# A change to a kernel

A Trainium2 kernel in Tile for eight cores. Each change is traced through the code before it is run; then its result is given, and at the end why.

## The inputs

From the reference program:

~~~python
kernel_name = 'mk_seq_preln_d1_jaxref_r2_cea20f'
~~~

The reference program's inputs, by name, type and shape, before any split over the cores:

~~~text
L0_attn_x: bfloat16 [4, 2048, 512]
L0_attn_ocr_context: bfloat16 [4, 1024, 512]
L0_attn_Wq: bfloat16 [512, 512]
L0_attn_bq: bfloat16 [512]
L0_attn_Wk: bfloat16 [512, 512]
L0_attn_bk: bfloat16 [512]
L0_attn_Wv: bfloat16 [512, 512]
L0_attn_bv: bfloat16 [512]
L0_attn_Wo: bfloat16 [512, 512]
L0_attn_bo: bfloat16 [512]
L0_attn_ocr_bias: bfloat16 [512]
L0_ffn_weight: bfloat16 [512, 512]
L0_ffn_bias: bfloat16 [512]
~~~

## The kernel

This version passes the check below.

~~~python
import math
import ml_dtypes
import numpy as np
import concourse.bass as bass
from concourse import mybir
BF = mybir.dt.bfloat16
F32 = mybir.dt.float32
I32 = mybir.dt.int32
AF = mybir.ActivationFunctionType
ALU = mybir.AluOpType
AX = mybir.AxisListType
PSUM = bass.MemoryType.PSUM
D = 512
SCALE = 1.0 / math.sqrt(32.0)
BAND = 0.1
EPS = 1e-5
def input_shard_spec():
    return {}
def _band_table():
    m = np.ones((128, 132), np.float32)
    for k in range(128):
        m[k, k:k + 5] = math.exp(BAND)
    return m.astype(ml_dtypes.bfloat16)
def _edge_table():
    t = np.ones((8, 128, 4), np.float32)
    e = math.exp(BAND)
    for r in range(8):
        if r % 2 == 0:
            t[r, 0, 0] = t[r, 0, 1] = t[r, 1, 1] = e
        else:
            t[r, 126, 2] = t[r, 127, 2] = t[r, 127, 3] = e
    return t.reshape(1024, 4).astype(ml_dtypes.bfloat16)
def kernel(tc, ins, outs):
    nc = tc.nc
    out = outs[0][:].flatten_outer_dims()
    xf = ins["L0_attn_x"][:].flatten_outer_dims()
    pid = nc.partition_id()
    ident_d = nc.inline_tensor(np.eye(128, dtype=ml_dtypes.bfloat16), name="ident_c")
    band_d = nc.inline_tensor(_band_table(), name="band_c")
    edge_d = nc.inline_tensor(_edge_table(), name="edge_c")
    from contextlib import ExitStack
    with ExitStack() as st:
        cp = st.enter_context(tc.tile_pool(name="const", bufs=1))
        big = st.enter_context(tc.tile_pool(name="big", bufs=1))
        wk = st.enter_context(tc.tile_pool(name="work", bufs=2))
        ep = st.enter_context(tc.tile_pool(name="exp", bufs=3))
        sps = st.enter_context(tc.tile_pool(name="sps", bufs=2, space=PSUM))
        ops = st.enter_context(tc.tile_pool(name="ops", bufs=1, space=PSUM))
        mps = st.enter_context(tc.tile_pool(name="mps", bufs=2, space=PSUM))
        ident = cp.tile([128, 128], BF, name="ident")
        nc.gpsimd.dma_start(out=ident[:], in_=ident_d[:, :])
        other = (pid // 2) * 2048 + (1 - pid % 2) * 1024
        xt = []
        def load_x(t):
            x_t = big.tile([128, D], BF, name=f"x{t}")
            off = pid * 1024 + t * 128 if t < 8 else other + (t - 8) * 128
            nc.sync.dma_start(out=x_t[:], in_=xf[bass.ds(off, 128), :])
            xt.append(x_t)
        wrow = {}
        def load_w(nm, a):
            w = wk.tile([128, D], BF, name="wraw", bufs=12)
            src = ins["L0_ffn_weight" if nm == "f" else f"L0_attn_W{nm}"]
            nc.gpsimd.dma_start(out=w[:], in_=src[a * 128:(a + 1) * 128, :])
            wrow[nm, a] = w
        for nm in "kqv":
            load_w(nm, 0)
        for t in range(16):
            load_x(t)
        def col(nm, key):
            b = cp.tile([128, 4], BF, name=nm)
            nc.gpsimd.dma_start(out=b[:], in_=ins[key][:].rearrange("(g p) -> p g", p=128))
            return b
        def rowb(nm, key):
            b = cp.tile([128, D], BF, name=nm)
            nc.gpsimd.dma_start(out=b[:], in_=ins[key][:].partition_broadcast(128))
            return b
        bq = col("bq", "L0_attn_bq")
        ob = col("ob", "L0_attn_ocr_bias")
        bk = col("bk", "L0_attn_bk")
        bv = rowb("bv", "L0_attn_bv")
        bo = rowb("bo", "L0_attn_bo")
        fb = rowb("fb", "L0_ffn_bias")
        band = cp.tile([128, 132], BF, name="band")
        nc.gpsimd.dma_start(out=band[:], in_=band_d[:, :])
        edge = cp.tile([128, 4], BF, name="edge")
        nc.gpsimd.dma_start(out=edge[:], in_=edge_d[bass.ds(pid * 128, 128), :])
        for nm in "kqvof":
            for a in range(4):
                if (nm, a) not in wrow:
                    load_w(nm, a)
        ones = cp.tile([128, 32], BF, name="ones")
        nc.vector.memset(ones[:], 1.0)
        mhalf = cp.tile([128, 1], F32, name="mhalf")
        nc.vector.memset(mhalf[:], -0.5)
        bqf = cp.tile([128, 4], F32, name="bqf")
        nc.vector.tensor_tensor(bqf[:], bq[:], ob[:], op=ALU.add)
        bkf = cp.tile([128, 4], F32, name="bkf")
        nc.vector.tensor_copy(bkf[:], bk[:])
        WT = {nm: big.tile([128, 4, D], BF, name=f"WT{nm}") for nm in "kqvof"}
        hT = big.tile([128, 4, 2048], BF, name="hT")
        KT = big.tile([128, 4, 2048], BF, name="KT")
        QT = big.tile([128, 4, 1024], BF, name="QT")
        V = big.tile([128, 16, D], BF, name="V")
        OT = big.tile([128, 4, 1024], BF, name="OT")
        def transpose4(src, dst, eng):
            ps = mps.tile([128, 4, 128], BF, name="tps", tag="m")
            for i in range(4):
                nc.tensor.transpose(ps[:, i, :], src[:, i * 128:(i + 1) * 128], ident[:])
            if eng == "a":
                nc.scalar.copy(dst, ps[:])
            else:
                nc.vector.tensor_copy(dst, ps[:])
        def wt_block(nm, a, eng="v", src=None):
            transpose4(wrow[nm, a] if src is None else src, WT[nm][:, :, a * 128:(a + 1) * 128], eng)
        def stats(src, tag):
            s6 = wk.tile([128, 6], F32, name="s6" + tag)
            nc.vector.bn_stats(s6[:], src)
            mv = wk.tile([128, 2], F32, name="mv" + tag)
            nc.vector.bn_aggr(mv[:], s6[:])
            ve = wk.tile([128, 1], F32, name="ve" + tag)
            nc.vector.tensor_scalar(ve[:], mv[:, 1:2], EPS, None, op0=ALU.add)
            rs = wk.tile([128, 1], F32, name="rs" + tag)
            nc.gpsimd.tensor_tensor(rs[:], ve[:], mhalf[:], op=ALU.pow)
            return mv, rs
        def ln_tile(t, eng="v"):
            mv, rs = stats(xt[t][:], "a")
            h = wk.tile([128, D], BF, name="h", bufs=3)
            nc.vector.tensor_scalar(h[:], xt[t][:], mv[:, 0:1], rs[:], op0=ALU.subtract, op1=ALU.mult)
            transpose4(h, hT[:, :, t * 128:(t + 1) * 128], eng)
        def proj_T(nm, g, b, dst, bias):
            ps = mps.tile([128, 512], F32, name="pps", tag="m")
            for i in range(4):
                nc.tensor.matmul(ps[:], WT[nm][:, i, g * 128:(g + 1) * 128], hT[:, i, b * 512:(b + 1) * 512],
                                 start=(i == 0), stop=(i == 3))
            nc.vector.tensor_scalar(dst[:, g, b * 512:(b + 1) * 512], ps[:], bias[:, g:g + 1], None, op0=ALU.add)
        def proj_V(g, b):
            ps = mps.tile([128, 4, 128], F32, name="vps", tag="m")
            for tt in range(4):
                t = b * 4 + tt
                for i in range(4):
                    nc.tensor.matmul(ps[:, tt, :], hT[:, i, t * 128:(t + 1) * 128], WT["v"][:, i, g * 128:(g + 1) * 128],
                                     start=(i == 0), stop=(i == 3))
            nc.vector.tensor_tensor(V[:, b * 4:(b + 1) * 4, g * 128:(g + 1) * 128], ps[:],
                                    bv[:, g * 128:(g + 1) * 128].unsqueeze(1).to_broadcast([128, 4, 128]), op=ALU.add)
        def attn_kt(c, g, kt, O, Dn):
            E = ep.tile([128, 4, 512], BF, name="E")
            for hp in range(2):
                S = sps.tile([128, 2, 512], F32, name="S")
                for j in range(2):
                    hh = hp * 2 + j
                    nc.tensor.matmul(S[:, j, :], KT[32 * hh:32 * hh + 32, g, kt * 128:(kt + 1) * 128],
                                     QT[32 * hh:32 * hh + 32, g, c * 512:(c + 1) * 512], start=True, stop=True)
                nc.scalar.activation(E[:, hp * 2:hp * 2 + 2, :], S[:], AF.Exp, scale=SCALE)
            if kt < 8:
                lo = max(kt * 128 - 2, c * 512)
                hi = min(kt * 128 + 130, c * 512 + 512)
                if lo < hi:
                    o = lo - (kt * 128 - 2)
                    sl = E[:, :, lo - c * 512:hi - c * 512]
                    nc.vector.tensor_tensor(sl, sl, band[:, o:o + hi - lo].unsqueeze(1).to_broadcast([128, 4, hi - lo]),
                                            op=ALU.mult)
            if kt == 8 and c == 1:
                sl = E[:, :, 510:512]
                nc.vector.tensor_tensor(sl, sl, edge[:, 0:2].unsqueeze(1).to_broadcast([128, 4, 2]), op=ALU.mult)
            if kt == 15 and c == 0:
                sl = E[:, :, 0:2]
                nc.vector.tensor_tensor(sl, sl, edge[:, 2:4].unsqueeze(1).to_broadcast([128, 4, 2]), op=ALU.mult)
            for hh in range(4):
                nc.tensor.matmul(O[32 * hh:32 * hh + 32, :], V[:, kt, g * 128 + hh * 32:g * 128 + hh * 32 + 32], E[:, hh, :],
                                 start=(kt == 0), stop=(kt == 15))
            for hh in range(4):
                nc.tensor.matmul(Dn[32 * hh:32 * hh + 32, :], ones[:], E[:, hh, :], start=(kt == 0), stop=(kt == 15))
        def attn_fin(c, g, O, Dn):
            rc = wk.tile([128, 512], F32, name="rc")
            nc.vector.reciprocal(rc[:], Dn[:])
            nc.vector.tensor_tensor(OT[:, g, c * 512:(c + 1) * 512], O[:], rc[:], op=ALU.mult)
        def quant(src, dst, tag):
            s3 = src.rearrange("p (b k) -> p b k", k=32)
            am = wk.tile([128, 16], F32, name="am" + tag)
            nc.vector.tensor_reduce(am[:], s3, axis=AX.X, op=ALU.max, apply_absolute_value=True)
            sc = wk.tile([128, 16], F32, name="sc" + tag)
            nc.vector.tensor_scalar(sc[:], am[:], 1.0 / 7.5, 1e-30, op0=ALU.mult, op1=ALU.max)
            inv = wk.tile([128, 16], F32, name="inv" + tag)
            nc.vector.reciprocal(inv[:], sc[:])
            y = wk.tile([128, 16, 32], F32, name="y" + tag)
            nc.vector.tensor_tensor(y[:], s3, inv[:].unsqueeze(2).to_broadcast([128, 16, 32]), op=ALU.mult)
            m = wk.tile([128, 16, 32], F32, name="m" + tag)
            nc.vector.tensor_scalar(m[:].bitcast(I32), y[:].bitcast(I32), 0x7F800000, None, op0=ALU.bitwise_and)
            nc.vector.tensor_scalar(m[:], m[:], 1.0, 1.5 * 2.0 ** 20, op0=ALU.max, op1=ALU.mult)
            nc.vector.tensor_tensor(y[:], y[:], m[:], op=ALU.add)
            nc.vector.tensor_tensor(y[:], y[:], m[:], op=ALU.subtract)
            nc.vector.tensor_tensor(dst.rearrange("p (b k) -> p b k", k=32), y[:],
                                    sc[:].unsqueeze(2).to_broadcast([128, 16, 32]), op=ALU.mult)
        def ffn_tile(t, ob_t):
            A = mps.tile([128, 512], F32, name="aps", tag="m")
            for g in range(4):
                nc.tensor.matmul(A[:], OT[:, g, t * 128:(t + 1) * 128], WT["o"][:, g, :], start=(g == 0), stop=(g == 3))
            xb = wk.tile([128, D], F32, name="xb")
            nc.gpsimd.tensor_tensor(xb[:], xt[t][:], bo[:], op=ALU.add)
            x1 = wk.tile([128, D], F32, name="x1")
            nc.vector.tensor_tensor(x1[:], A[:], xb[:], op=ALU.add)
            mv, rs = stats(x1[:], "f")
            h2 = wk.tile([128, D], F32, name="h2")
            nc.vector.tensor_scalar(h2[:], x1[:], mv[:, 0:1], rs[:], op0=ALU.subtract, op1=ALU.mult)
            x1b = wk.tile([128, D], F32, name="x1b")
            nc.gpsimd.tensor_tensor(x1b[:], x1[:], fb[:], op=ALU.add)
            xd = wk.tile([128, D], BF, name="xd")
            quant(h2[:], xd[:], "f")
            xdT = wk.tile([128, 4, 128], BF, name="xdT")
            transpose4(xd, xdT[:], "v")
            F = mps.tile([128, 512], F32, name="fps", tag="m")
            for i in range(4):
                nc.tensor.matmul(F[:], xdT[:, i, :], WT["f"][:, i, :], start=(i == 0), stop=(i == 3))
            nc.vector.tensor_tensor(ob_t[:], F[:], x1b[:], op=ALU.add)
        wt_block("k", 0, "a")
        wt_block("q", 0, "a")
        wt_block("v", 0, "a")
        for t in range(4):
            ln_tile(t, "a" if t % 2 else "v")
        gp = st.enter_context(tc.tile_pool(name="gather", bufs=2))
        ov = out.rearrange("(r t p) f -> p r t f", r=8, p=128)
        def send_tile(t):
            mine = gp.tile([128, D], BF, name="mine")
            ffn_tile(t, mine)
            every = gp.tile([128, 8, D], BF, name="every")
            with tc.collective(replica_groups=[list(range(8))], shared_outs=[every[:]], sems=1) as cc:
                (recv,) = cc.sems
                inc = cc.remote_dma_broadcast_einops(every[:], mine[:], remote_sem=recv, repeat="R p f -> S p R f")
                cc.wait_inc(recv, inc, acquire=[every[:]])
            nc.sync.dma_start(out=ov[:, :, t, :], in_=every[:])
        for c in range(2):
            for g in range(4):
                O = ops.tile([128, 512], F32, name="O")
                Dn = ops.tile([128, 512], F32, name="Dn")
                if c == 0:
                    proj_T("q", g, 0, QT, bqf)
                for b in range(4):
                    if c == 0 and g == 0 and b > 0:
                        for t in range(4 * b, 4 * b + 4):
                            ln_tile(t)
                    if c == 0:
                        proj_T("k", g, b, KT, bkf)
                        proj_V(g, b)
                    for kt in range(4 * b, 4 * b + 4):
                        attn_kt(c, g, kt, O, Dn)
                if c == 0:
                    proj_T("q", g, 1, QT, bqf)
                    if g < 3:
                        for nm in "kqv":
                            wt_block(nm, g + 1)
                    wt_block("o", g)
                    wd = wk.tile([128, D], BF, name="wd")
                    quant(wrow["f", g][:], wd[:], "w")
                    wt_block("f", g, src=wd)
                attn_fin(c, g, O, Dn)
            for tt in range(4):
                send_tile(c * 4 + tt)
~~~

## The check

Each version is built for the chip and then run in the instruction-level simulator with its race detector on. The run must end, and the outputs must be finite and agree with the reference within bounds. A version can fail by a data race, a semaphore race, a deadlock, NaN or inf, wrong values, a read of memory that it has not written, or a refusal by the build. The simulator fills memory that was never written with NaN and refuses most reads of bytes that still belong to an earlier tile. Tile gives a tile its slot at its first write; tiles of one tag take their slots in the order in which the code first writes them, while other ready work may be reordered; a deadlock over slots is found when the kernel is built.

## Change 1, to the kernel above

~~~diff
--- before.py
+++ after.py
@@ -1,4 +1,6 @@
 import math
+from collections import deque
+from contextlib import ExitStack
 import ml_dtypes
 import numpy as np
 import concourse.bass as bass
@@ -35,223 +37,394 @@
     out = outs[0][:].flatten_outer_dims()
     xf = ins["L0_attn_x"][:].flatten_outer_dims()
     pid = nc.partition_id()
+    other = (pid // 2) * 2048 + (1 - pid % 2) * 1024
     ident_d = nc.inline_tensor(np.eye(128, dtype=ml_dtypes.bfloat16), name="ident_c")
     band_d = nc.inline_tensor(_band_table(), name="band_c")
     edge_d = nc.inline_tensor(_edge_table(), name="edge_c")
-    from contextlib import ExitStack
+    ENG = mybir.EngineType
     with ExitStack() as st:
         cp = st.enter_context(tc.tile_pool(name="const", bufs=1))
         big = st.enter_context(tc.tile_pool(name="big", bufs=1))
         wk = st.enter_context(tc.tile_pool(name="work", bufs=2))
-        ep = st.enter_context(tc.tile_pool(name="exp", bufs=3))
-        sps = st.enter_context(tc.tile_pool(name="sps", bufs=2, space=PSUM))
+        ep = st.enter_context(tc.tile_pool(name="exp", bufs=4))
+        gp = st.enter_context(tc.tile_pool(name="gather", bufs=2))
+        sps = st.enter_context(tc.tile_pool(name="sps", bufs=3, space=PSUM))
         ops = st.enter_context(tc.tile_pool(name="ops", bufs=1, space=PSUM))
-        mps = st.enter_context(tc.tile_pool(name="mps", bufs=2, space=PSUM))
-        ident = cp.tile([128, 128], BF, name="ident")
-        nc.gpsimd.dma_start(out=ident[:], in_=ident_d[:, :])
-        other = (pid // 2) * 2048 + (1 - pid % 2) * 1024
-        xt = []
+        mps = st.enter_context(tc.tile_pool(name="mps", bufs=1, space=PSUM))
+        xt = {}
         def load_x(t):
             x_t = big.tile([128, D], BF, name=f"x{t}")
             off = pid * 1024 + t * 128 if t < 8 else other + (t - 8) * 128
             nc.sync.dma_start(out=x_t[:], in_=xf[bass.ds(off, 128), :])
-            xt.append(x_t)
+            xt[t] = x_t
         wrow = {}
-        def load_w(nm, a):
-            w = wk.tile([128, D], BF, name="wraw", bufs=12)
+        def load_w(nm, a, eng):
+            w = wk.tile([128, D], BF, name="wraw", bufs=14)
             src = ins["L0_ffn_weight" if nm == "f" else f"L0_attn_W{nm}"]
-            nc.gpsimd.dma_start(out=w[:], in_=src[a * 128:(a + 1) * 128, :])
+            eng.dma_start(out=w[:], in_=src[a * 128:(a + 1) * 128, :])
             wrow[nm, a] = w
+        ident = cp.tile([128, 128], BF, name="ident")
+        nc.scalar.dma_start(out=ident[:], in_=ident_d[:, :])
         for nm in "kqv":
-            load_w(nm, 0)
-        for t in range(16):
+            load_w(nm, 0, nc.scalar)
+        for t in range(8):
             load_x(t)
         def col(nm, key):
             b = cp.tile([128, 4], BF, name=nm)
-            nc.gpsimd.dma_start(out=b[:], in_=ins[key][:].rearrange("(g p) -> p g", p=128))
+            nc.scalar.dma_start(out=b[:], in_=ins[key][:].rearrange("(g p) -> p g", p=128))
             return b
         def rowb(nm, key):
             b = cp.tile([128, D], BF, name=nm)
-            nc.gpsimd.dma_start(out=b[:], in_=ins[key][:].partition_broadcast(128))
+            nc.sync.dma_start(out=b[:], in_=ins[key][:].partition_broadcast(128))
             return b
         bq = col("bq", "L0_attn_bq")
         ob = col("ob", "L0_attn_ocr_bias")
         bk = col("bk", "L0_attn_bk")
         bv = rowb("bv", "L0_attn_bv")
+        band = cp.tile([128, 132], BF, name="band")
+        nc.sync.dma_start(out=band[:], in_=band_d[:, :])
+        edge = cp.tile([128, 4], BF, name="edge")
+        nc.sync.dma_start(out=edge[:], in_=edge_d[bass.ds(pid * 128, 128), :])
+        for t in range(8, 16):
+            load_x(t)
         bo = rowb("bo", "L0_attn_bo")
         fb = rowb("fb", "L0_ffn_bias")
-        band = cp.tile([128, 132], BF, name="band")
-        nc.gpsimd.dma_start(out=band[:], in_=band_d[:, :])
-        edge = cp.tile([128, 4], BF, name="edge")
-        nc.gpsimd.dma_start(out=edge[:], in_=edge_d[bass.ds(pid * 128, 128), :])
-        for nm in "kqvof":
+        for a in range(1, 4):
+            for nm in "kqv":
+                load_w(nm, a, nc.sync)
+        for nm in "of":
             for a in range(4):
-                if (nm, a) not in wrow:
-                    load_w(nm, a)
+                load_w(nm, a, nc.sync)
         ones = cp.tile([128, 32], BF, name="ones")
         nc.vector.memset(ones[:], 1.0)
         mhalf = cp.tile([128, 1], F32, name="mhalf")
         nc.vector.memset(mhalf[:], -0.5)
         bqf = cp.tile([128, 4], F32, name="bqf")
-        nc.vector.tensor_tensor(bqf[:], bq[:], ob[:], op=ALU.add)
         bkf = cp.tile([128, 4], F32, name="bkf")
-        nc.vector.tensor_copy(bkf[:], bk[:])
+        nc.gpsimd.tensor_tensor(bqf[:], bq[:], ob[:], op=ALU.add)
+        nc.gpsimd.tensor_copy(bkf[:], bk[:])
         WT = {nm: big.tile([128, 4, D], BF, name=f"WT{nm}") for nm in "kqvof"}
         hT = big.tile([128, 4, 2048], BF, name="hT")
         KT = big.tile([128, 4, 2048], BF, name="KT")
         QT = big.tile([128, 4, 1024], BF, name="QT")
         V = big.tile([128, 16, D], BF, name="V")
         OT = big.tile([128, 4, 1024], BF, name="OT")
-        def transpose4(src, dst, eng):
-            ps = mps.tile([128, 4, 128], BF, name="tps", tag="m")
+        acc = [big.tile([128, 512], F32, name=f"acc{c}") for c in range(4)]
+        def misc(shape, dt, pro=False):
+            if pro:
+                return sps.tile(shape, dt, name="pm", tag="S")
+            return mps.tile(shape, dt, name="mm", tag="m")
+        def copy(dst, src, eng):
+            (nc.scalar.copy if eng == "a" else nc.vector.tensor_copy)(dst, src)
+        def transpose4(src, dst, eng="v", pro=False):
+            ps = misc([128, 4, 128], BF, pro)
             for i in range(4):
                 nc.tensor.transpose(ps[:, i, :], src[:, i * 128:(i + 1) * 128], ident[:])
-            if eng == "a":
-                nc.scalar.copy(dst, ps[:])
-            else:
-                nc.vector.tensor_copy(dst, ps[:])
-        def wt_block(nm, a, eng="v", src=None):
-            transpose4(wrow[nm, a] if src is None else src, WT[nm][:, :, a * 128:(a + 1) * 128], eng)
-        def stats(src, tag):
-            s6 = wk.tile([128, 6], F32, name="s6" + tag)
+            copy(dst, ps[:], eng)
+        def wt_block(nm, a, eng="v", src=None, pro=False):
+            transpose4(wrow[nm, a] if src is None else src, WT[nm][:, :, a * 128:(a + 1) * 128], eng, pro)
+        def stats(src, tag, bufs=2):
+            s6 = wk.tile([128, 6], F32, name="s6" + tag, bufs=bufs)
             nc.vector.bn_stats(s6[:], src)
-            mv = wk.tile([128, 2], F32, name="mv" + tag)
+            mv = wk.tile([128, 2], F32, name="mv" + tag, bufs=bufs)
             nc.vector.bn_aggr(mv[:], s6[:])
-            ve = wk.tile([128, 1], F32, name="ve" + tag)
-            nc.vector.tensor_scalar(ve[:], mv[:, 1:2], EPS, None, op0=ALU.add)
-            rs = wk.tile([128, 1], F32, name="rs" + tag)
+            ve = wk.tile([128, 1], F32, name="ve" + tag, bufs=bufs)
+            nc.gpsimd.tensor_scalar(ve[:], mv[:, 1:2], EPS, None, op0=ALU.add)
+            rs = wk.tile([128, 1], F32, name="rs" + tag, bufs=bufs)
             nc.gpsimd.tensor_tensor(rs[:], ve[:], mhalf[:], op=ALU.pow)
             return mv, rs
-        def ln_tile(t, eng="v"):
-            mv, rs = stats(xt[t][:], "a")
+        ln = {}
+        def ln_a(t):
+            ln[t] = stats(xt[t][:], "a", bufs=4)
+        def ln_b(t, eng="v", pro=False):
+            mv, rs = ln.pop(t)
             h = wk.tile([128, D], BF, name="h", bufs=3)
             nc.vector.tensor_scalar(h[:], xt[t][:], mv[:, 0:1], rs[:], op0=ALU.subtract, op1=ALU.mult)
-            transpose4(h, hT[:, :, t * 128:(t + 1) * 128], eng)
-        def proj_T(nm, g, b, dst, bias):
-            ps = mps.tile([128, 512], F32, name="pps", tag="m")
-            for i in range(4):
-                nc.tensor.matmul(ps[:], WT[nm][:, i, g * 128:(g + 1) * 128], hT[:, i, b * 512:(b + 1) * 512],
+            transpose4(h, hT[:, :, t * 128:(t + 1) * 128], eng, pro)
+        cur = {}
+        def proj_T(nm, g, lo, n, part, pro=False, eng="v"):
+            dst, bias = (QT, bqf) if nm == "q" else (KT, bkf)
+            if part in (0, None):
+                cur[nm] = misc([128, 512], F32, pro)
+            ps = cur[nm]
+            for i in ((0, 1) if part == 0 else (2, 3) if part == 1 else range(4)):
+                nc.tensor.matmul(ps[:, :n], WT[nm][:, i, g * 128:(g + 1) * 128], hT[:, i, lo:lo + n],
                                  start=(i == 0), stop=(i == 3))
-            nc.vector.tensor_scalar(dst[:, g, b * 512:(b + 1) * 512], ps[:], bias[:, g:g + 1], None, op0=ALU.add)
-        def proj_V(g, b):
-            ps = mps.tile([128, 4, 128], F32, name="vps", tag="m")
-            for tt in range(4):
-                t = b * 4 + tt
+            if part != 0:
+                if eng == "a":
+                    nc.scalar.activation(dst[:, g, lo:lo + n], ps[:, :n], AF.Identity, bias=bias[:, g:g + 1])
+                else:
+                    nc.vector.tensor_scalar(dst[:, g, lo:lo + n], ps[:, :n], bias[:, g:g + 1], None, op0=ALU.add)
+        def proj_V(g, t0, n, part, pro=False):
+            if part in (0, None):
+                cur["v"] = misc([128, 4, 128], F32, pro)
+            ps = cur["v"]
+            rng = range(n) if part is None else range(n // 2) if part == 0 else range(n // 2, n)
+            for tt in rng:
                 for i in range(4):
-                    nc.tensor.matmul(ps[:, tt, :], hT[:, i, t * 128:(t + 1) * 128], WT["v"][:, i, g * 128:(g + 1) * 128],
-                                     start=(i == 0), stop=(i == 3))
-            nc.vector.tensor_tensor(V[:, b * 4:(b + 1) * 4, g * 128:(g + 1) * 128], ps[:],
-                                    bv[:, g * 128:(g + 1) * 128].unsqueeze(1).to_broadcast([128, 4, 128]), op=ALU.add)
-        def attn_kt(c, g, kt, O, Dn):
-            E = ep.tile([128, 4, 512], BF, name="E")
+                    nc.tensor.matmul(ps[:, tt, :], hT[:, i, (t0 + tt) * 128:(t0 + tt + 1) * 128],
+                                     WT["v"][:, i, g * 128:(g + 1) * 128], start=(i == 0), stop=(i == 3))
+            if part != 0:
+                nc.vector.tensor_tensor(V[:, t0:t0 + n, g * 128:(g + 1) * 128], ps[:, :n, :],
+                                        bv[:, g * 128:(g + 1) * 128].unsqueeze(1).to_broadcast([128, n, 128]), op=ALU.add)
+        Es, Ss = {}, {}
+        units = [(c, 0, kp, kp == 0, kp == 3, "A") for c in range(4) for kp in range(4)]
+        units += [(c, 0, kp, kp == 4, kp == 7, "B") for c in range(4) for kp in range(4, 8)]
+        units += [(c, 1, kp, kp == 0, kp == 7, "") for c in range(4) for kp in range(8)]
+        units += [(c, g, kp, kp == 0, kp == 7, "") for c in range(4) for g in (2, 3) for kp in range(8)]
+        NU = len(units)
+        def qk(u):
+            c, g, kp = units[u][:3]
             for hp in range(2):
-                S = sps.tile([128, 2, 512], F32, name="S")
-                for j in range(2):
-                    hh = hp * 2 + j
-                    nc.tensor.matmul(S[:, j, :], KT[32 * hh:32 * hh + 32, g, kt * 128:(kt + 1) * 128],
-                                     QT[32 * hh:32 * hh + 32, g, c * 512:(c + 1) * 512], start=True, stop=True)
-                nc.scalar.activation(E[:, hp * 2:hp * 2 + 2, :], S[:], AF.Exp, scale=SCALE)
-            if kt < 8:
-                lo = max(kt * 128 - 2, c * 512)
-                hi = min(kt * 128 + 130, c * 512 + 512)
-                if lo < hi:
+                S = sps.tile([128, 2, 2, 256], F32, name="S", tag="S")
+                Ss[u, hp] = S
+            for k in range(2):
+                for hh in range(4):
+                    nc.tensor.matmul(Ss[u, hh // 2][:, hh % 2, k, :],
+                                     KT[32 * hh:32 * hh + 32, g, (2 * kp + k) * 128:(2 * kp + k + 1) * 128],
+                                     QT[32 * hh:32 * hh + 32, g, c * 256:(c + 1) * 256], start=True, stop=True)
+        def exps(u):
+            E = ep.tile([128, 4, 2, 256], BF, name="E")
+            Es[u] = E
+            for hp in range(2):
+                nc.scalar.activation(E[:, hp * 2:hp * 2 + 2], Ss.pop((u, hp))[:], AF.Exp, scale=SCALE)
+        def bands(u):
+            c, g, kp = units[u][:3]
+            E = Es[u]
+            for k in range(2):
+                kt = 2 * kp + k
+                lo, hi = max(kt * 128 - 2, c * 256), min(kt * 128 + 130, c * 256 + 256)
+                todo = []
+                if kt < 8 and lo < hi:
                     o = lo - (kt * 128 - 2)
-                    sl = E[:, :, lo - c * 512:hi - c * 512]
-                    nc.vector.tensor_tensor(sl, sl, band[:, o:o + hi - lo].unsqueeze(1).to_broadcast([128, 4, hi - lo]),
-                                            op=ALU.mult)
-            if kt == 8 and c == 1:
-                sl = E[:, :, 510:512]
-                nc.vector.tensor_tensor(sl, sl, edge[:, 0:2].unsqueeze(1).to_broadcast([128, 4, 2]), op=ALU.mult)
-            if kt == 15 and c == 0:
-                sl = E[:, :, 0:2]
-                nc.vector.tensor_tensor(sl, sl, edge[:, 2:4].unsqueeze(1).to_broadcast([128, 4, 2]), op=ALU.mult)
-            for hh in range(4):
-                nc.tensor.matmul(O[32 * hh:32 * hh + 32, :], V[:, kt, g * 128 + hh * 32:g * 128 + hh * 32 + 32], E[:, hh, :],
-                                 start=(kt == 0), stop=(kt == 15))
-            for hh in range(4):
-                nc.tensor.matmul(Dn[32 * hh:32 * hh + 32, :], ones[:], E[:, hh, :], start=(kt == 0), stop=(kt == 15))
-        def attn_fin(c, g, O, Dn):
-            rc = wk.tile([128, 512], F32, name="rc")
-            nc.vector.reciprocal(rc[:], Dn[:])
-            nc.vector.tensor_tensor(OT[:, g, c * 512:(c + 1) * 512], O[:], rc[:], op=ALU.mult)
+                    todo.append((lo - c * 256, hi - c * 256, band[:, o:o + hi - lo]))
+                if kt == 8 and c == 3:
+                    todo.append((254, 256, edge[:, 0:2]))
+                if kt == 15 and c == 0:
+                    todo.append((0, 2, edge[:, 2:4]))
+                for a, b, m in todo:
+                    sl = E[:, :, k, a:b]
+                    nc.vector.tensor_tensor(sl, sl, m.unsqueeze(1).to_broadcast([128, 4, b - a]), op=ALU.mult)
+        def pv(u):
+            c, g, kp, first, last, half = units[u]
+            E = Es.pop(u)
+            if first:
+                cur["o"] = ops.tile([128, 512], F32, name="O")
+            O = cur["o"]
+            for k in range(2):
+                kt = 2 * kp + k
+                for hh in range(4):
+                    nc.tensor.matmul(O[32 * hh:32 * hh + 32, 0:256], V[:, kt, g * 128 + hh * 32:g * 128 + hh * 32 + 32],
+                                     E[:, hh, k, :], start=(first and k == 0), stop=(last and k == 1), skip_group_check=True)
+                for hh in range(4):
+                    nc.tensor.matmul(O[32 * hh:32 * hh + 32, 256:512], ones[:], E[:, hh, k, :],
+                                     start=False, stop=(last and k == 1), skip_group_check=True)
+        dq = deque()
+        def fin(u):
+            c, g, kp, first, last, half = units[u]
+            if not last:
+                return
+            if half == "A":
+                nc.vector.tensor_copy(acc[c][:], cur["o"][:])
+                return
+            if half == "B":
+                od = acc[c]
+                nc.vector.tensor_tensor(od[:], od[:], cur["o"][:], op=ALU.add)
+            else:
+                od = wk.tile([128, 512], F32, name="od")
+                nc.vector.tensor_copy(od[:], cur["o"][:])
+            for q in range(2):
+                dq.append(lambda q=q: nc.vector.reciprocal(od[:, 256 + 128 * q:384 + 128 * q], od[:, 256 + 128 * q:384 + 128 * q]))
+            dq.append(lambda: nc.vector.tensor_tensor(OT[:, g, c * 256:(c + 1) * 256], od[:, 0:256], od[:, 256:512], op=ALU.mult))
         def quant(src, dst, tag):
             s3 = src.rearrange("p (b k) -> p b k", k=32)
             am = wk.tile([128, 16], F32, name="am" + tag)
+            sc = wk.tile([128, 16], F32, name="sc" + tag)
+            inv = wk.tile([128, 16], F32, name="inv" + tag)
+            y = wk.tile([128, 16, 32], F32, name="y" + tag)
+            m = wk.tile([128, 16, 32], F32, name="m" + tag)
             nc.vector.tensor_reduce(am[:], s3, axis=AX.X, op=ALU.max, apply_absolute_value=True)
-            sc = wk.tile([128, 16], F32, name="sc" + tag)
             nc.vector.tensor_scalar(sc[:], am[:], 1.0 / 7.5, 1e-30, op0=ALU.mult, op1=ALU.max)
-            inv = wk.tile([128, 16], F32, name="inv" + tag)
             nc.vector.reciprocal(inv[:], sc[:])
-            y = wk.tile([128, 16, 32], F32, name="y" + tag)
+            yield
             nc.vector.tensor_tensor(y[:], s3, inv[:].unsqueeze(2).to_broadcast([128, 16, 32]), op=ALU.mult)
-            m = wk.tile([128, 16, 32], F32, name="m" + tag)
             nc.vector.tensor_scalar(m[:].bitcast(I32), y[:].bitcast(I32), 0x7F800000, None, op0=ALU.bitwise_and)
+            yield
             nc.vector.tensor_scalar(m[:], m[:], 1.0, 1.5 * 2.0 ** 20, op0=ALU.max, op1=ALU.mult)
             nc.vector.tensor_tensor(y[:], y[:], m[:], op=ALU.add)
+            yield
             nc.vector.tensor_tensor(y[:], y[:], m[:], op=ALU.subtract)
             nc.vector.tensor_tensor(dst.rearrange("p (b k) -> p b k", k=32), y[:],
                                     sc[:].unsqueeze(2).to_broadcast([128, 16, 32]), op=ALU.mult)
-        def ffn_tile(t, ob_t):
-            A = mps.tile([128, 512], F32, name="aps", tag="m")
-            for g in range(4):
-                nc.tensor.matmul(A[:], OT[:, g, t * 128:(t + 1) * 128], WT["o"][:, g, :], start=(g == 0), stop=(g == 3))
-            xb = wk.tile([128, D], F32, name="xb")
-            nc.gpsimd.tensor_tensor(xb[:], xt[t][:], bo[:], op=ALU.add)
-            x1 = wk.tile([128, D], F32, name="x1")
-            nc.vector.tensor_tensor(x1[:], A[:], xb[:], op=ALU.add)
-            mv, rs = stats(x1[:], "f")
-            h2 = wk.tile([128, D], F32, name="h2")
-            nc.vector.tensor_scalar(h2[:], x1[:], mv[:, 0:1], rs[:], op0=ALU.subtract, op1=ALU.mult)
-            x1b = wk.tile([128, D], F32, name="x1b")
-            nc.gpsimd.tensor_tensor(x1b[:], x1[:], fb[:], op=ALU.add)
-            xd = wk.tile([128, D], BF, name="xd")
-            quant(h2[:], xd[:], "f")
-            xdT = wk.tile([128, 4, 128], BF, name="xdT")
-            transpose4(xd, xdT[:], "v")
-            F = mps.tile([128, 512], F32, name="fps", tag="m")
-            for i in range(4):
-                nc.tensor.matmul(F[:], xdT[:, i, :], WT["f"][:, i, :], start=(i == 0), stop=(i == 3))
-            nc.vector.tensor_tensor(ob_t[:], F[:], x1b[:], op=ALU.add)
-        wt_block("k", 0, "a")
-        wt_block("q", 0, "a")
-        wt_block("v", 0, "a")
-        for t in range(4):
-            ln_tile(t, "a" if t % 2 else "v")
-        gp = st.enter_context(tc.tile_pool(name="gather", bufs=2))
+            yield
         ov = out.rearrange("(r t p) f -> p r t f", r=8, p=128)
-        def send_tile(t):
-            mine = gp.tile([128, D], BF, name="mine")
-            ffn_tile(t, mine)
+        def send(t, mine):
             every = gp.tile([128, 8, D], BF, name="every")
             with tc.collective(replica_groups=[list(range(8))], shared_outs=[every[:]], sems=1) as cc:
                 (recv,) = cc.sems
                 inc = cc.remote_dma_broadcast_einops(every[:], mine[:], remote_sem=recv, repeat="R p f -> S p R f")
                 cc.wait_inc(recv, inc, acquire=[every[:]])
             nc.sync.dma_start(out=ov[:, :, t, :], in_=every[:])
-        for c in range(2):
+        def ffn(t, pro=False):
+            xb = wk.tile([128, D], F32, name="xb")
+            nc.gpsimd.tensor_tensor(xb[:], xt[t][:], bo[:], op=ALU.add)
+            A = misc([128, 512], F32, pro)
             for g in range(4):
-                O = ops.tile([128, 512], F32, name="O")
-                Dn = ops.tile([128, 512], F32, name="Dn")
-                if c == 0:
-                    proj_T("q", g, 0, QT, bqf)
+                nc.tensor.matmul(A[:], OT[:, g, t * 128:(t + 1) * 128], WT["o"][:, g, :], start=(g == 0), stop=(g == 3))
+                if g == 1:
+                    yield 526
+            x1 = wk.tile([128, D], F32, name="x1")
+            nc.vector.tensor_tensor(x1[:], A[:], xb[:], op=ALU.add)
+            mv, rs = stats(x1[:], "f")
+            x1b = wk.tile([128, D], F32, name="x1b")
+            nc.gpsimd.tensor_tensor(x1b[:], x1[:], fb[:], op=ALU.add)
+            yield 526
+            h2 = wk.tile([128, D], F32, name="h2")
+            nc.vector.tensor_scalar(h2[:], x1[:], mv[:, 0:1], rs[:], op0=ALU.subtract, op1=ALU.mult)
+            xd = wk.tile([128, D], BF, name="xd")
+            for _ in quant(h2[:], xd[:], "f"):
+                yield 0
+            xdT = wk.tile([128, 4, 128], BF, name="xdT")
+            transpose4(xd, xdT[:], "v", pro)
+            yield 264
+            F = misc([128, 512], F32, pro)
+            for i in range(4):
+                nc.tensor.matmul(F[:], xdT[:, i, :], WT["f"][:, i, :], start=(i == 0), stop=(i == 3))
+                if i == 1:
+                    yield 526
+            mine = gp.tile([128, D], BF, name="mine")
+            nc.vector.tensor_tensor(mine[:], F[:], x1b[:], op=ALU.add)
+            send(t, mine)
+            yield 526
+        def wf_block(a):
+            wd = wk.tile([128, D], BF, name="wd")
+            for _ in quant(wrow["f", a][:], wd[:], "f"):
+                yield 0
+            wt_block("f", a, src=wd)
+            yield 264
+        def chain(*gens):
+            for g_ in gens:
+                yield from g_
+        def one(fn, cost):
+            fn()
+            yield cost
+        def kv_fill(g, b):
+            proj_T("k", g, b * 512, 512, 0)
+            yield 526
+            proj_T("k", g, b * 512, 512, 1)
+            yield 526
+            proj_V(g, b * 4, 4, 0)
+            yield 528
+            proj_V(g, b * 4, 4, 1)
+            yield 528
+        def q_fill(g, b):
+            proj_T("q", g, b * 512, 512, 0)
+            yield 526
+            proj_T("q", g, b * 512, 512, 1)
+            yield 526
+        def w_fill(g):
+            for nm in "kqv":
+                wt_block(nm, g)
+                yield 264
+        def ln_fill(t0):
+            ln_a(t0)
+            yield 0
+            ln_a(t0 + 1)
+            yield 0
+            ln_b(t0)
+            yield 264
+            ln_b(t0 + 1)
+            yield 264
+        with tc.manual_schedule(engines={ENG.PE, ENG.Activation, ENG.DVE}):
+            wt_block("k", 0, "a", pro=True)
+            wt_block("q", 0, "a", pro=True)
+            for t in range(4):
+                ln_a(t)
+            for t in range(2):
+                ln_b(t, "a" if t % 2 else "v", pro=True)
+            wt_block("v", 0, "a", pro=True)
+            proj_T("q", 0, 0, 256, None, pro=True, eng="a")
+            proj_T("k", 0, 0, 256, None, pro=True)
+            qk(0)
+            proj_V(0, 0, 2, None)
+            fill = []
+            def own_rest():
+                for t in range(2, 8, 2):
+                    ln_b(t)
+                    ln_b(t + 1)
+                    if t < 6:
+                        ln_a(t + 2)
+                        ln_a(t + 3)
+                    proj_T("k", 0, t * 128, 256, None)
+                    proj_V(0, t, 2, None)
+                    yield 1000
+                    proj_T("q", 0, t * 128, 256, None)
+                    yield 526
+            fill.append((own_rest(), [1, 3, 2, 7, 3, 11]))
+            for t in range(8, 16, 2):
+                fill.append((ln_fill(t), 14))
+            for b in (2, 3):
+                fill.append((kv_fill(0, b), 15 + 2 * (b - 2)))
+            for g in (1, 2, 3):
+                d = {1: 31, 2: 63, 3: 71}[g]
+                fill.append((w_fill(g), d))
+                fill.append((q_fill(g, 0), d))
                 for b in range(4):
-                    if c == 0 and g == 0 and b > 0:
-                        for t in range(4 * b, 4 * b + 4):
-                            ln_tile(t)
-                    if c == 0:
-                        proj_T("k", g, b, KT, bkf)
-                        proj_V(g, b)
-                    for kt in range(4 * b, 4 * b + 4):
-                        attn_kt(c, g, kt, O, Dn)
-                if c == 0:
-                    proj_T("q", g, 1, QT, bqf)
-                    if g < 3:
-                        for nm in "kqv":
-                            wt_block(nm, g + 1)
-                    wt_block("o", g)
-                    wd = wk.tile([128, D], BF, name="wd")
-                    quant(wrow["f", g][:], wd[:], "w")
-                    wt_block("f", g, src=wd)
-                attn_fin(c, g, O, Dn)
-            for tt in range(4):
-                send_tile(c * 4 + tt)
+                    fill.append((kv_fill(g, b), d + 2 * b))
+                fill.append((q_fill(g, 1), d + 8))
+                if g > 1:
+                    for a in (2 * g - 4, 2 * g - 3):
+                        fill.append((wf_block(a), 80))
+            for a in range(4):
+                fill.append((one(lambda a=a: wt_block("o", a), 264), 79))
+            fq = deque(fill)
+            ready = {80: 0, 96: 1, 112: 2}
+            def run_fill(u):
+                spent = 0
+                while fq:
+                    gen, dl = fq[0]
+                    if isinstance(dl, list):
+                        if not dl:
+                            fq.popleft()
+                            continue
+                        if spent >= 500 and dl[0] > u + 1:
+                            return
+                        spent += max(next(gen), 130)
+                        dl.pop(0)
+                        continue
+                    if spent >= 500 and dl > u + 1:
+                        return
+                    v = next(gen, None)
+                    if v is None:
+                        fq.popleft()
+                        continue
+                    spent += max(v, 260)
+            for u in range(NU):
+                exps(u)
+                if u + 1 < NU:
+                    pass
+                if u in ready:
+                    c = ready[u] * 2
+                    fq.append((ffn(c), 999))
+                    fq.append((ffn(c + 1), 999))
+                if u + 1 < NU:
+                    qk(u + 1)
+                if u > 0:
+                    pv(u - 1)
+                    fin(u - 1)
+                if dq:
+                    dq.popleft()()
+                bands(u)
+                run_fill(u)
+            pv(NU - 1)
+            fin(NU - 1)
+            while fq:
+                run_fill(999)
+            while dq:
+                dq.popleft()()
+            ga, gb = ffn(6, True), ffn(7, True)
+            alive = [ga, gb]
+            while alive:
+                for g_ in list(alive):
+                    if next(g_, None) is None:
+                        alive.remove(g_)
~~~

### Trace

1. Hunks in order.
- Imports and `ENG`: no buffers.
- Pools: `exp` has 4 slots, `sps` 3, `mps` 1, `ops` 1; `gather` opens earlier.
- Loads: moved to the scalar and sync queues, reordered; `wraw` gets 14 slots.
- `bqf`, `bkf` and `ve` move to gpsimd.
- New `acc0..3`; `misc` puts PSUM tiles asked for with `pro=True` in tag `S`, the others in tag `m`.
- `proj_T`/`proj_V` take column ranges and halves.
- Attention becomes 128 `units` over 256 queries and two key tiles; `O` holds output and denominator in one bank.
- `fin` defers reciprocals and the `OT` write to `dq`.
- FFN, weights and projections become generators emptied by `run_fill`; PE, Activation and DVE go under `tc.manual_schedule`.

2. PSUM space. `S` is [128,2,2,256] F32, 4096 bytes, two banks; three slots take 6. `O` takes 1 and `m` takes 1. The total is 8 of 8 banks, which fits.

3. SBUF space. In KiB per partition: the x tiles 16, WT 20, hT 16, KT 16, QT 8, V 16, OT 8, acc 8, `every` and `mine` 18, `wraw` 14, seven F32 work tags 28, `xd`/`wd`/`xdT` 6, `h` 3, `E` 16, constants about 4, small statistics a few. That is near 200 against about 208 usable. The margin exceeds 5 KiB.

4. Can two groups in the one `O` bank spoil each other? For quadrant `hh`, the first matmul is `start=(first and k == 0)` on columns 0:256. The Trainium skill's PSUM page states that this clears the bits of the whole bank in the written quadrants. The denominator matmul has `start=False` on 256:512, finds clear bits and overwrites; k=1 adds to both. Each `hh` is its own quadrant, and all four starts precede the denominators. The accumulation is right.

5. Do different row tiles write one bank in `qk`? Index `[hh % 2, k]` of tile `hh // 2` gives each `hh` its own 2 KiB bank, and k=0 and k=1 in that bank share row tile `hh`. The second `start=True` clears bits, while the data of k=0 stays. Nothing accumulates there, so this closes.

6. Slots of `S`. Units u and u+1 want two each out of three. `exps(u)` is emitted before `qk(u + 1)` and is the only reader of the old pair, so the slots come free without a later instruction. Tag `m`, with one slot, is used by one generator at a time: `run_fill` works on `fq[0]` until it ends. The final pair `ga`, `gb` uses tag `S` with at most two live. No cycle is seen.

7. Loads and new operands. The first 14 `wraw` tiles reach `o,1`; the next six wait for k0, q0, v0, k1, q1, v1 to be transposed, none of which needs those later weights. The gpsimd operands are all SBUF. The scalar `Identity` takes PSUM input and an F32 [128,1] bias, which is legal.

8. Now who writes KT before each read? The prologue runs `ln_b` for t = 0 and 1 only, then `proj_T("k", 0, 0, 256, None, pro=True)`. So KT[:, 0, 0:256] is written and nothing beyond it. QT[:, 0, 0:256] is written too. `qk(0)` is unit (0,0,0): keys 0:256. It is covered.

9. Loop trip u = 0. The order in the body is `exps(0)`, then `qk(u + 1)`, then `bands(0)`, then `run_fill(0)`. `units[1]` is (0, 0, 1), so `qk(1)` reads `KT[32 * hh:32 * hh + 32, g, (2 * kp + k) * 128:(2 * kp + k + 1) * 128]`: g = 0, columns 256:384 and 384:512.

10. Which line writes columns 256:512 of group 0? Only `own_rest` at t = 2: `proj_T("k", 0, t * 128, 256, None)`. `own_rest` is a generator in `fill`; its body first runs at `next(gen)` inside `run_fill(0)`, after `qk(1)`. Even hT for tiles 2 and 3 is made there, by `ln_b(2)` and `ln_b(3)`. The deadline list `[1, 3, 2, 7, 3, 11]` makes the step run in trip 0, yet at the end of it.

11. Could scheduling repair the order? PE is in the `manual_schedule` set, and dependencies follow traced order: the later write of KT is made to wait for the earlier read, not the reverse. So `qk(1)` reads KT bytes nobody has written. KT has one slot in `big` and already owns it through the prologue write, so these bytes hold the simulator's NaN fill. The result would go into S, then `exps(1)`, then `O`.

12. Trip u = 1 repeats it. `qk(2)` wants keys 512:768, while `run_fill(1)` later takes the q step (526) and then, with deadline 2, the K step for t = 4. `qk(3)` at u = 2 likewise precedes the t = 6 step. By contrast, unit 16 (keys 1024:1280) is read at u = 15, and `kv_fill(0, 2)` with deadline 15 is finished by `run_fill(14)`; that one is covered.

13. `pv` lags by one unit: `pv(1)` is emitted at u = 2, after the V step of `run_fill(0)`. That is covered.

14. `OT` before the FFN. Unit 79 is (0,3,7), the last of c = 0. At u = 80 `fin(79)` queues three items and one is popped: reciprocal half 0. `run_fill(79)` empties everything with deadline up to 80, so `run_fill(80)` starts `ffn(0)` and emits g = 0, 1 (526, then returns). At u = 81 reciprocal half 1 is popped, then `run_fill(81)` emits g = 2, 3 and reads OT[:, 3, 0:128]. The multiply that writes it is popped at u = 82. This is a second read before the write, of the same kind.

15. Ranking. No build refusal, race or slot cycle was found. The read of KT[:, 0, 256:512] in `qk(1)` is certain on any schedule that keeps traced dependencies and comes first; OT[:, 3, 0:128] at u = 81 follows. NaN would be its consequence, but the fault met first is the read of never-written memory. The forecast is a failure by an unwritten read.

Verdict before the run: it reads memory that it has not written, or goes out of bounds (chance of passing: 4 in 100).

### Result

The version read memory that it had not written, or went out of bounds.

~~~text
concourse.bass_interp.WorkerFailure: Worker process crashed during simulation: 1 (exit code 1), 2 (exit code 1), 3 (exit code 1), 4 (exit code 1), 5 (exit code 1), 6 (exit code 1), 7 (exit code 1), 8 (exit code 1)
Worker 1 raised RuntimeError: Attempt to read data for sbuf tensor KT_229 (id: 61) accessed memory that's uninitialized
(The other workers' errors are in this exception's `raised`, and on stderr.)
~~~

## Trying a fix

Steps 9 to 12: all eight workers' KT_229 message fits `qk(1)`, which reads keys 256:512 before `own_rest` writes them. A repair must advance every own-key step one trip. Step 14's OT read recurs at u = 81, 97 and 113, so `ready` moves too.

~~~diff
--- before.py
+++ after.py
@@ -361,5 +361,7 @@
                     proj_T("q", 0, t * 128, 256, None)
                     yield 526
-            fill.append((own_rest(), [1, 3, 2, 7, 3, 11]))
+            rest = own_rest()
+            next(rest)
+            fill.append((rest, [3, 1, 7, 2, 11]))
             for t in range(8, 16, 2):
                 fill.append((ln_fill(t), 14))
@@ -379,5 +381,5 @@
                 fill.append((one(lambda a=a: wt_block("o", a), 264), 79))
             fq = deque(fill)
-            ready = {80: 0, 96: 1, 112: 2}
+            ready = {82: 0, 98: 1, 114: 2}
             def run_fill(u):
                 spent = 0
~~~

Keys 256:512 now come before the loop, 512:768 in `run_fill(0)` and 768:1024 in `run_fill(1)`, each ahead of its `qk`. The FFN starts after the multiply popped at 82, 98 or 114, and its last pair ends at 125. Counted by trips, group 3's first K block ends at 70, before `qk(72)`. No buffer is added. The collective inside the manual schedule is the main untested risk. Chance of passing: 79 in 100.

The patched version passed the check.

The patched version passes, so the collective also worked inside the manual schedule; it was not run on a chip. The patch cures both reads, though no run tested the `ready` hunk alone. The K/V step for t = 2 moves ahead of the loop, trip 0 now takes the one for t = 4, and the FFN starts two trips later. "A repair must advance" is too strong: `qk(u + 1)` could follow `run_fill(u)`. The "last pair" ending at 125 is `ffn(4)` and `ffn(5)`; `ffn(6)` and `ffn(7)` follow the loop. The `KT_229` message is printed for worker 1 alone; of the other seven only the crash is shown. Group 3's first K columns are complete at trip 68; trip 70 is where the V steps of `kv_fill(3, 0)` end.

## Why change 1 failed

The rule: a dependency follows traced order, so a write traced after a read cannot feed it. The same rule covers a write deferred to `dq`: the multiply must be popped before the FFN's read is traced.

The first kernel traced `proj_T("k", g, b, KT, bkf)` before `attn_kt`, and `attn_fin` before `send_tile`. A chip would be harmed too: the scores would use whatever SBUF held (not run).

The trace in hindsight. Steps 9 and 10 decided it. Step 12 recounts correctly, and so does its contrast with `kv_fill(0, 2)`, which ends in `run_fill(14)`.

The second fault, in step 14, recounts correctly as well. The failing run stopped before reaching it. The patched version does not have it, since `ready = {82: 0, 98: 1, 114: 2}` starts `ffn(0)` in `run_fill(82)`, and that trip pops the multiply from `dq` first.

The failing run already settled that the build accepted the program, including the spaces of steps 2 and 3.

To carry over. When projections move into generators drained after a prefetching `qk(u + 1)`, list for each unit which drain call writes its columns and confirm that call is traced before the read; do the same for work deferred to a queue like `dq`.
